# Differential attention, feed-forward, gated convolution and mixture-of-experts stages in sequence

A Trainium2 kernel in raw Bass, and a series of changes to it. Each change is traced through the code, then its result is given.

The kernel runs its stages one function at a time, passing activations through DRAM tensors such as `parts`, `values`, `heads`, `x2` and `x3`. Inside a stage each engine has its own instruction stream and steps through groups of 512 tokens, heads or batches with `turns`, which peels the first and last turns around a hardware loop. Semaphore counts order the engines, and `Chain` counts a vector instruction's dependence on earlier vector instructions. In `experts`, each of 16 groups visits 18 experts: the tensor engine makes the hidden layer and, in `down`, two output tiles per `yp` tensor, the scalar engine applies Silu, and the vector engine gates and sums into `ya`. The bank `tp[1]` serves both the transposes of `xn` and the two halves of the bias product, guarded by `be_ready` and `be_read`.

## The inputs

The reference program's inputs, by name, type and shape:

~~~text
L0_attn_x: float32 [8, 1024, 256]
L0_attn_Wq1: float32 [256, 256]
L0_attn_Wq2: float32 [256, 256]
L0_attn_Wk1: float32 [256, 256]
L0_attn_Wk2: float32 [256, 256]
L0_attn_Wv: float32 [256, 512]
L0_attn_Wo: float32 [512, 256]
L0_attn_lq1: float32 [16, 16]
L0_attn_lk1: float32 [16, 16]
L0_attn_lq2: float32 [16, 16]
L0_attn_lk2: float32 [16, 16]
L0_ffn_W1: float32 [1024, 256]
L0_ffn_b1: float32 [1024]
L0_ffn_W2: float32 [256, 1024]
L0_ffn_b2: float32 [256]
L1_attn_W1: float32 [256, 512]
L1_attn_b1: float32 [512]
L1_attn_W2: float32 [256, 256]
L1_attn_b2: float32 [256]
L1_attn_conv_shared_weight: float32 [16, 15]
L1_ffn_gate_w: float32 [16, 256]
L1_ffn_gate_b: float32 [16]
L1_ffn_We1: float32 [16, 256, 128]
L1_ffn_be1: float32 [16, 128]
L1_ffn_We2: float32 [16, 128, 256]
L1_ffn_be2: float32 [16, 256]
L1_ffn_We3: float32 [16, 256, 128]
L1_ffn_be3: float32 [16, 128]
L1_ffn_ws1: float32 [256, 256]
L1_ffn_bs1: float32 [256]
L1_ffn_ws2: float32 [256, 256]
L1_ffn_bs2: float32 [256]
L1_ffn_ws3: float32 [256, 256]
L1_ffn_bs3: float32 [256]
~~~

## The kernel

This version passes the check below. Parts that the changes do not touch are left out, as marked.

~~~python
import math
from contextlib import ExitStack
import concourse.bass as bass
from concourse import mybir
F32, BF16 = mybir.dt.float32, mybir.dt.bfloat16
ALU, ACT, AX = mybir.AluOpType, mybir.ActivationFunctionType, mybir.AxisListType
P = 128
B, S, E = 8, 1024, 256
H, D = 16, 16
VD = 2 * D
VC = VD + 1
EC = E // P
GT = 4
GN = GT * P
G = B * S // GN
GB = S // GN
SB = S // P
MATS = 4
FF = 4 * E
FM = FF // P
K = 15
PAD = K // 2
NE, NG, INTER, NSH = 16, 4, 128, 2
NX = NE + NSH
EPG = NE // NG
EPS = 1e-5
LAM_INIT = 0.8 - 0.6 * math.exp(-0.3 * (12 - 1))
MASKED = -1e30
BIG = 1e30
class Chain:
    def __init__(self, eng, sem, per_turn=0):
        self.eng, self.sem, self.per, self.base, self.n = eng, sem, per_turn, 0, 0
    def turn(self, g):
        assert self.n in (0, self.per), (self.n, self.per)
        self.base, self.n = g * self.per, 0
    def mark(self, ins):
        ins.then_inc(self.sem, 1)
        self.n += 1
    def wait(self):
        self.eng.wait_ge(self.sem, self.base + self.n)
    def link(self, ins):
        self.mark(ins)
        self.wait()
def at(ap, g):
    one = ap[g:g + 1] if isinstance(g, int) else ap[bass.ds(g, 1)]
    names = [f"d{n}" for n in range(len(ap.shape) - 1)]
    return one.rearrange(f"a {' '.join(names)} -> (a {names[0]}) {' '.join(names[1:])}")
def turns(eng, n, unroll, body):
    for r in range(unroll):
        body(r, 0, r, unroll)
    with eng.Fori(1, n // unroll - 1) as i:
        for r in range(unroll):
            body(i * unroll + r, i, r, unroll)
    i = n // unroll - 1
    for r in range(unroll):
        body(i * unroll + r, i, r, unroll - 1 - r)
def wait_pos(eng, sem, value):
    if not isinstance(value, int) or value > 0:
        eng.wait_ge(sem, value)
def wait_apart(eng, go, sem, value):
    if not isinstance(value, int):
        value = eng.snap(value)
    eng.wait_ge(go, 1)
    eng.wait_ge(sem, value)
class Mem:
    def __init__(self, nc, ctx, tag):
        self.nc, self.ctx, self.tag = nc, ctx, tag
    def sb(self, name, shape, dt=F32):
        return self.ctx.enter_context(self.nc.sbuf_tensor(f"{self.tag}_{name}", shape, dt))
    def ps(self, name, shape=(P, 512)):
        return self.ctx.enter_context(self.nc.psum_tensor(f"{self.tag}_{name}", list(shape), F32))
    def sem(self, name):
        return self.nc.semaphore(f"{self.tag}_{name}").__enter__()
    def sems(self, name, n):
        return [self.sem(f"{name}{i}") for i in range(n)]
def mean_var(v, chain, go, src, stats, mv, tiles):
    for t in range(tiles):
        chain.mark(v.bn_stats(stats[:, t, :], src(t)))
    wait_apart(v, go, chain.sem, chain.base + chain.n)
    for t in range(tiles):
        chain.mark(v.bn_aggr(mv[:, t, :], stats[:, t, :]))
    chain.wait()
def bcast(ap, shape):
    return ap.to_broadcast(shape)
def prepare(nc, m, I, C):
    with ExitStack() as ctx:
        t = Mem(nc, ctx, "pre")
        wload, small = t.sem("wload"), t.sem("small")
# ... lines 89 to 101 left out
        def _(sp):
# ... lines 103 to 113 left out
            for name in ("xw1", "xw3"):
                we, ws = {"xw1": ("We1", "ws1"), "xw3": ("We3", "ws3")}[name]
                for c in range(EC):
                    sp.dma_start(C[name][:, c, 0:NE], I[we].rearrange("e (c p) n -> c p e n", p=P)[c]).then_inc(C["s_moe"], 16)
                    sp.dma_start(C[name][:, c, NE:NX], I[ws].rearrange("(c p) (x n) -> c p x n", p=P, x=NSH)[c]).then_inc(C["s_moe"], 16)
                    n0 += 2
            sp.dma_start(C["xw2"][:, 0:NE], I["We2"].rearrange("e p n -> p e n")).then_inc(C["s_moe"], 16)
            sp.dma_start(C["xw2"][:, NE:NX], I["ws2"].rearrange("(x p) n -> p x n", p=P)).then_inc(C["s_moe"], 16)
            sp.dma_start(C["xb1"][:], I["xb1"]).then_inc(C["s_moe"], 16)
            sp.dma_start(C["xb3"][:], I["xb3"]).then_inc(C["s_moe"], 16)
            sp.dma_start(C["xb2"][:], I["be2"]).then_inc(C["s_moe"], 16)
            sp.dma_start(C["bs2"][:], I["bs2"].partition_broadcast(P)).then_inc(C["s_moe"], 16)
            sp.dma_start(C["gw"][:], I["gw"].rearrange("(c p) e -> p c e", p=P)).then_inc(C["s_moe"], 16)
# ... lines 127 to 158 left out
        def _(pe):
            pe.wait_ge(vec, 3)
            nc.tensor.matmul(psum[:, 0:2], ones[:], part[:], start=True, stop=True).then_inc(tot, 1)
        @block.scalar
        def _(act):
# ... lines 164 to 202 left out
def project(nc, I, C, x_in, parts, values):
    with ExitStack() as ctx:
# ... lines 205 to 220 left out
        NQ = MATS * EC
# ... lines 222 to 229 left out
            def body(g, i, r, left):
                if left >= 2:
                    sp.wait_ge(xn_ready, g + 1)
                    sp.dma_start(x[:, r], at(xg, g + 2)).then_inc(x_loaded[r], 16)
                for n in range(NQ):
                    sp.wait_ge(parts_ready, g * NQ + n + 1)
                    sp.dma_start(part_dst(i, r, n), pt[:, n % 4]).then_inc(part_stored[n % 4], 16)
                sp.wait_ge(v_copied, g * GT + GT + 2)
                sp.dma_start(value_dst(i, r), vs[:, r].rearrange("p h t v -> p h (t v)")).then_inc(v_stored[r], 16)
# ... lines 239 to 262 left out
            def pre(g, r):
                st.turn(g)
                v.wait_ge(x_loaded[r], pre_load(g))
                mean_var(v, st, C["go"], lambda t: x[:, r, t], stats, mv, GT)
                v.tensor_scalar(var[:], mv[:, :, 1], EPS, None, ALU.add).then_inc(var_ready, 1)
                v.wait_ge(rstd_ready, g + 1)
                for t in range(GT):
                    ins = v.tensor_scalar(xn[:, t], x[:, r, t], mv[:, t, 0:1], rstd[:, t:t + 1], ALU.subtract, ALU.mult)
                ins.then_inc(xn_ready, 1)
# ... lines 272 to 274 left out
            def body(g, i, r, left):
                sp_.turn(g)
                for n in range(NQ):
                    if n == 4 and left:
                        loads["n"] = 16 * (i + 1 + r)
                        pre(g + 1, (r + 1) % 2)
                    v.wait_ge(hi_ready, g * NQ + n + 1)
                    v.tensor_tensor(rest[:, n % 2], qk[n % 4][:], pt[:, n % 4, 0], ALU.subtract).then_inc(qk_split, 1)
                    v.wait_ge(qk_split, g * NQ + n + 1 + 4)
                    sp_.link(v.tensor_copy(pt[:, n % 4, 1], rest[:, n % 2]))
                    v.tensor_tensor(pt[:, n % 4, 2], rest[:, n % 2], pt[:, n % 4, 1], ALU.subtract).then_inc(parts_ready, 1)
# ... lines 286 to 300 left out
            def body(g, i, r, left):
                for n in range(NQ):
                    act.wait_ge(qk_ready, g * NQ + n + 1)
                    act.wait_ge(part_stored[n % 4], 16 * (g * (NQ // 4) + n // 4 + 1))
                    act.activation(pt[:, n % 4, 0], qk[n % 4][:], ACT.Copy).then_inc(hi_ready, 1)
                if left:
                    xt_copy(g + 1, (r + 1) % 2)
                act.wait_ge(v_stored[r], 16 * (i + 1))
                for t in range(GT):
                    act.wait_ge(v_ready, g * GT + t + 1)
                    act.activation(vs[:, r, :, t, 0:VD], vp[t % 2][:].rearrange("p (h v) -> p h v", h=H),
                                   ACT.Copy).then_inc(v_copied, 1)
# ... lines 313 to 323 left out
            def body(g, i, r, left):
                pe.wait_ge(xt_ready, (g + 1) * EC)
                for n in range(NQ):
                    pe.wait_ge(qk_split, g * NQ + n + 1)
                    for c in range(EC):
                        ins = nc.tensor.matmul(qk[n % 4][:], C["wqk"][:, n // EC, c, n % EC * P:(n % EC + 1) * P],
                                               xt[:, r, c], start=(c == 0), stop=(c == EC - 1))
                    ins.then_inc(qk_ready, 1)
                if left:
                    transposes(g + 1)
                for t in range(GT):
                    pe.wait_ge(v_copied, g * GT + t + 1)
                    for c in range(EC):
                        ins = nc.tensor.matmul(vp[t % 2][:], xt[:, r, c, t * P:(t + 1) * P], C["wv"][:, c],
                                               start=(c == 0), stop=(c == EC - 1))
                    ins.then_inc(v_ready, 1)
            transposes(0)
            turns(pe, G, 2, body)
def attend(nc, I, C, parts, values, heads):
    PAIRS = [(0, 0), (0, 1), (1, 0), (1, 1), (0, 2), (2, 0)]
    KR = len(PAIRS) * D
    SL = 4
    T = B * H
    HB = GN // P
    SCALE = 1.0 / math.sqrt(D)
    MB = 64
    OW = MB + VC
    ST = [(half, j, mp, max(0, j - HB * half) * P) for half in (1, 0) for j in range(HB * (half + 1)) for mp in range(2)]
    NST = len(ST)
    at_st = {(half, j): n for n, (half, j, mp, off) in enumerate(ST) if mp}
    NSEL = 2 * 2 * HB
    ITEMS = [(mp, i) for mp in range(2) for k in range(HB) for i in (HB + k, k)]
    NI = len(ITEMS)
    ITEM_AT = [0, 2, 4, 6, 8, 10, 12, 14, 16, 18, 19, 20, 21, 22, 23, 23]
    LAG = 5
# ... lines 359 to 361 left out
    with ExitStack() as ctx:
# ... lines 363 to 384 left out
        LOADS = 16 * (2 * len(PAIRS) + 1)
        PLACED = 16 * 3
# ... lines 387 to 403 left out
            def body(t, i, r, left):
                if left >= 1:
                    place(t + 1, (r + 1) % SL)
                if left >= 3:
                    wait_pos(sp, pv_done[0], t)
                    load(t + 3, (r + 3) % SL)
                if not isinstance(t, int) or t:
                    store(t - 1, (r - 1) % 2)
# ... lines 412 to 420 left out
        def _(pe):
# ... lines 422 to 439 left out
            def pv(t, s, half, j):
                last = HB * (half + 1) - 1
                if j == 0:
                    wait_pos(pe, o_copied[half], t)
                pe.wait_ge(exp_done, t * NST + at_st[half, j] + 1)
                off = max(0, j - HB * half) * P
                if j >= HB * half:
# ... lines 447 to 460 left out
            def body(t, i, r, left):
                s, s1, s2 = r, (r - 1) % SL, (r + 2) % SL
                first = isinstance(t, int) and t == 0
                pe.wait_ge(max_placed[s], PLACED * (i + 1))
                if left >= 2:
                    pe.wait_ge(loaded[s2], LOADS * (i + 1 + (r >= 2)))
                for n in range(NST):
                    scores(t, s, n)
                    if n == 0 and left >= 1:
                        wait_pos(pe, ot_read, 2 * (t - 1))
                        max_rows(t + 1)
                    if not first and n == END1_AT:
                        end(t - 1, 1, left >= 1)
                    if not first and n in PV0_AT:
                        pv(t - 1, s1, 0, PV0_AT[n])
                    if not first and n == END0_AT:
                        end(t - 1, 0, False)
                    if n in PV1_AT:
                        pv(t, s, 1, PV1_AT[n])
                    if left >= 2:
                        for k in range(NI):
                            if ITEM_AT[k] == n:
                                max_item(t + 2, s2, k)
# ... lines 484 to 498 left out
        def _(act):
# ... lines 500 to 503 left out
            def body(t, i, r, left):
                for n, (half, j, mp, off) in enumerate(ST):
                    if j == 0 and mp == 0:
                        wait_pos(act, pv_done[half], t)
                    act.wait_ge(st_ready, t * NST + n + 1)
                    act.activation(pr[half][:, mp, j, off:GN], stp[n % 2][:, off:GN], ACT.Exp, scale=SCALE).then_inc(exp_done, 1)
                    if n == COPY0_AT and not (isinstance(t, int) and t == 0):
                        copy_o(t - 1, 0)
                copy_o(t, 1)
            COPY0_AT = 7
            turns(act, T, SL, body)
            copy_o(T - 1, 0)
        @block.gpsimd
        def _(pool):
            pool.memset(ops[KR:KR + 3, :, :, :].rearrange("p s m n -> p (s m n)"), 1.0).then_inc(ones_set, 1)
            def body(t, i, r, left):
                for n, (half, j, mp, off) in enumerate(ST):
                    if j >= HB * half:
                        wait_apart(pool, ones_set, exp_done, t * NST + n + 1)
                        d = pr[half][:, mp, j, off:off + P]
                        pool.affine_select(out=d, in_=d, compare_op=ALU.is_ge, fill=0.0, base=0,
                                           pattern=[[1, P]], channel_multiplier=-1).then_inc(masked, 1)
            turns(pool, T, SL, body)
        @block.vector
        def _(v):
            for half in range(2):
                v.memset(op[half][32:64, :], 0.0).then_inc(rows_set, 1)
            mc = Chain(v, mt_chain, 3)
# ... lines 532 to 537 left out
            def max_parts(t, s, uses):
                mc.turn(t)
                v.wait_ge(mt_ready, t + 1)
                v.tensor_scalar(mneg[:, 0], tp[0:2 * SB, 0:P], -1.0, None, ALU.mult).then_inc(mt_read, 1)
                v.wait_ge(mt_read, t + 1)
                if not isinstance(uses, int) or uses:
# ... lines 544 to 561 left out
            def body(t, i, r, left):
                if left >= 1:
                    max_parts(t + 1, r, i + 1)
                for n in range(NI):
                    if left >= 2:
                        reduce_item(t + 2, n)
                    if n in NORM_AT and not (isinstance(t, int) and t == 0):
                        norm(t - 1, (r - 1) % 2, 2 * i + (r - 1) // 2, NORM_AT[n])
            NORM_AT = {1: 1, 6: 0}
# ... lines 571 to 579 left out
    def __init__(self, m, C):
        self.asked, self.told, self.C = m.sem("var_ready"), m.sem("rstd_ready"), C
# ... lines 582 to 587 left out
def merge_and_ffn(nc, I, C, heads, x_in, x_out):
    HC = H * VD // P
    with ExitStack() as ctx:
# ... lines 591 to 611 left out
        NTP = HC + EC
# ... lines 613 to 618 left out
            def body(g, i, r, left):
                sp.wait_ge(x1_ready, g + 1)
                if left >= 2:
                    load(g + 2, i + 1, r)
                sp.wait_ge(out_ready, g + 1)
                sp.dma_start(at(og, g), xo[:, r]).then_inc(x_stored[r], 16)
# ... lines 625 to 635 left out
            def body(g, i, r, left):
                if left:
                    serve_a(3 + 4 * g)
                power.serve(nc, pool, var[:], rstd[:], 3 + 4 * g + (3 if left else 0))
# ... lines 640 to 642 left out
        def _(pe):
            pe.wait_ge(C["s_ffn"], 48)
            def transposed(src, n):
                pass
            def merge(g, base):
                pe.wait_ge(on_ready, g + 1)
                for c in range(HC):
                    wait_pos(pe, tp_copied, base + c - 1)
                    for t in range(GT):
                        ins = nc.tensor.transpose(tp[c % 2][:, t * P:(t + 1) * P], on[:, t, c * P:(c + 1) * P], C["ident"][:])
                    ins.then_inc(tp_ready, 1)
                for t in range(GT):
                    pe.wait_ge(tp_copied, base + HC)
                    if t % 2 == 0:
                        wait_pos(pe, ya_read, g)
# ... lines 658 to 660 left out
                    ins.then_inc(ya_ready, 1)
            def turn_x(g, base):
                pe.wait_ge(xn_ready, g + 1)
                for c in range(EC):
                    pe.wait_ge(tp_copied, base + HC + c - 1)
                    for t in range(GT):
                        ins = nc.tensor.transpose(tp[c % 2][:, t * P:(t + 1) * P], xn[:, t, c * P:(c + 1) * P], C["ident"][:])
                    ins.then_inc(tp_ready, 1)
            def body(g, i, r, left):
                pe.wait_ge(tp_copied, (g + 1) * NTP)
                for n in range(FM):
                    pe.wait_ge(gelu_done, g * FM + n + 1)
                    for c in range(EC):
                        ins = nc.tensor.matmul(hp[n % 2][:], C["w1t"][:, c, n * P:(n + 1) * P], xt[:, c], start=(c == 0), stop=(c == EC - 1))
                    ins.then_inc(hid_ready, 1)
                if left:
                    merge(g + 1, (g + 1) * NTP)
                pe.wait_ge(gelu_done, (g + 1) * FM + 2)
                for t in range(GT):
                    if t % 2 == 0:
                        wait_pos(pe, yo_read, 2 * g - 1 + t // 2)
                    for n in range(FM):
                        ins = nc.tensor.matmul(yo[t // 2][:, t % 2 * E:(t % 2 + 1) * E], ht[:, n, t * P:(t + 1) * P],
                                               C["w2t"][:, n], start=(n == 0), stop=(n == FM - 1))
                    ins.then_inc(yo_ready, 1)
                if left:
                    turn_x(g + 1, (g + 1) * NTP)
# ... lines 688 to 691 left out
        def _(act):
            act.sem_inc(gelu_done, 2)
            def group(g, base):
                act.wait_ge(centred, g + 1)
                act.activation(sq[:], xc[:], ACT.Square).then_inc(squared, 1)
                for c in range(HC):
                    act.wait_ge(tp_ready, base + c + 1)
                    act.activation(mt[:, c], tp[c % 2][:], ACT.Copy).then_inc(tp_copied, 1)
            def x_group(base):
                for c in range(EC):
                    act.wait_ge(tp_ready, base + HC + c + 1)
                    act.activation(xt[:, c], tp[c % 2][:], ACT.Copy).then_inc(tp_copied, 1)
            def body(g, i, r, left):
                for n in range(FM):
                    act.wait_ge(hid_ready, g * FM + n + 1)
                    act.activation(ht[:, n], hp[n % 2][:], ACT.Gelu, bias=C["b1"][:, n:n + 1]).then_inc(gelu_done, 1)
                    if n == FM // 2 and left:
                        act.wait_ge(centred, g + 2)
                        act.activation(sq[:], xc[:], ACT.Square).then_inc(squared, 1)
                if left:
                    for c in range(HC):
                        act.wait_ge(tp_ready, (g + 1) * NTP + c + 1)
                        act.activation(mt[:, c], tp[c % 2][:], ACT.Copy).then_inc(tp_copied, 1)
                    x_group((g + 1) * NTP)
            group(0, 0)
            x_group(0)
            turns(act, G, 2, body)
        @block.vector
        def _(v):
            for r in range(2):
                v.sem_inc(x_stored[r], 16)
            hch, ach, bch, cch = Chain(v, hc, 4), Chain(v, s1, 3 * GT - 1), Chain(v, s2, 2 * GT), Chain(v, s3, 2 * GT + GT)
            def head_norm(g, r, uses, k):
                hch.turn(g)
                v.wait_ge(h_loaded[r], 16 * uses)
                src = os_[:, r].rearrange("p h t v -> p (h t) v")
                shape = [P, H * GT, VD]
                hch.link(v.tensor_reduce(hm[:], src, AX.X, ALU.add))
                hch.link(v.tensor_scalar(hm[:], hm[:], 1.0 / VD, None, ALU.mult))
                v.tensor_tensor(xc[:], src, bcast(hm[:].unsqueeze(2), shape), ALU.subtract).then_inc(centred, 1)
                v.wait_ge(squared, g + 1)
                hch.link(v.tensor_reduce(hv[:], sq[:], AX.X, ALU.add))
                power.ask(v, v.tensor_scalar(hv[:], hv[:], 1.0 / VD, EPS, ALU.mult, ALU.add), k)
                hch.link(v.tensor_scalar(hr[:], hr[:], 1.0 - LAM_INIT, None, ALU.mult))
                dst = on[:].rearrange("p t (h v) -> p h t v", h=H)
                hrv = hr[:].rearrange("p (h t) -> p h t", h=H)
                for t in range(GT):
                    ins = v.tensor_tensor(dst[:, :, t], xc[:].rearrange("p (h t) v -> p h t v", h=H)[:, :, t],
                                          bcast(hrv[:, :, t:t + 1], [P, H, VD]), ALU.mult)
                ins.then_inc(on_ready, 1)
            def merged(g, r, uses, k):
                ach.turn(g)
                bch.turn(g)
                v.wait_ge(ya_ready, (g + 1) * GT)
                y = lambda t: ya[t // 2][:, t % 2 * E:(t % 2 + 1) * E]
                mean_var(v, ach, C["go"], y, stats, mv, GT)
                power.ask(v, v.tensor_scalar(var[:], mv[:, :, 1], EPS, None, ALU.add), k)
                for t in range(GT):
                    ins = v.tensor_scalar(yn[:, t], y(t), mv[:, t, 0:1], rstd[:, t:t + 1], ALU.subtract, ALU.mult)
                    if t == GT - 1:
                        ins.then_inc(ya_read, 1)
                    else:
                        ach.mark(ins)
                v.wait_ge(ya_read, g + 1)
                v.wait_ge(x_loaded[r], 16 * uses)
                v.tensor_tensor(x1[:, r], xs[:, r], yn[:], ALU.add).then_inc(x1_ready, 1)
                v.wait_ge(x1_ready, g + 1)
                mean_var(v, bch, C["go"], lambda t: x1[:, r, t], stats, mv, GT)
                power.ask(v, v.tensor_scalar(var[:], mv[:, :, 1], EPS, None, ALU.add), k + 1)
                for t in range(GT):
                    ins = v.tensor_scalar(xn[:, t], x1[:, r, t], mv[:, t, 0:1], rstd[:, t:t + 1], ALU.subtract, ALU.mult)
                ins.then_inc(xn_ready, 1)
            def finish(g, i, r, k):
                cch.turn(g)
                wait_pos(v, out_ready, g)
                for n in range(2):
                    v.wait_ge(yo_ready, g * GT + 2 * n + 2)
                    v.tensor_tensor(yb[:, 2 * n:2 * n + 2], yo[n][:].rearrange("p (t e) -> p t e", t=2),
                                    bcast(C["b2"][:].unsqueeze(1), [P, 2, E]), ALU.add).then_inc(yo_read, 1)
                v.wait_ge(yo_read, 2 * g + 2)
                mean_var(v, cch, C["go"], lambda t: yb[:, t], stats, mv, GT)
                power.ask(v, v.tensor_scalar(var[:], mv[:, :, 1], EPS, None, ALU.add), k)
                for t in range(GT):
                    cch.mark(v.tensor_scalar(yb[:, t], yb[:, t], mv[:, t, 0:1], rstd[:, t:t + 1], ALU.subtract, ALU.mult))
                v.wait_ge(x_stored[r], 16 * (i + 1))
                cch.wait()
                v.tensor_tensor(xo[:, r], x1[:, r], yb[:], ALU.add).then_inc(out_ready, 1)
            def body(g, i, r, left):
                if left:
                    head_norm(g + 1, (r + 1) % 2, i + 1 + r, 3 + 4 * g)
                    merged(g + 1, (r + 1) % 2, i + 1 + r, 3 + 4 * g + 1)
                finish(g, i, r, 3 + 4 * g + (3 if left else 0))
# ... lines 784 to 786 left out
def convolve(nc, I, C, x_in, x_out):
    NT = 5
    TILES = [(c, h) for c in range(EC) for h in range(GB)]
    NTL = len(TILES)
    with ExitStack() as ctx:
# ... lines 792 to 812 left out
        def _(sp):
            def body(b, i, r, left):
                sp.wait_ge(out_ready, b + 1)
                sp.dma_start(at(og, b), xo[:, r]).then_inc(x_stored[r], 16)
                if left >= 2:
                    sp.dma_start(xs[:, r], at(xg, b + 2)).then_inc(x_loaded[r], 16)
# ... lines 819 to 825 left out
            def body(b, i, r, left):
                if left:
                    power.serve(nc, pool, var[:], rstd[:], 1 + 2 * b)
                power.serve(nc, pool, var[:], rstd[:], 1 + 2 * b + (1 if left else 0))
# ... lines 830 to 832 left out
        def _(pe):
            pe.wait_ge(C["s_conv"], 64)
            pe.wait_ge(edges, 2 + EC * NT)
            def gates(b):
                pe.wait_ge(xn_ready, b + 1)
                for n, (c, h) in enumerate(TILES):
                    wait_pos(pe, tp_copied, b * NTL + n - 1)
                    for t in range(GT):
                        ins = nc.tensor.transpose(tp[n % 2][:, t * P:(t + 1) * P], xn[:, h * GT + t, c * P:(c + 1) * P], C["ident"][:])
                    ins.then_inc(tp_ready, 1)
                pe.wait_ge(tp_copied, (b + 1) * NTL)
                for n, (c, h) in enumerate(TILES):
                    for dst, ready, read, col in ((gpp, g_ready, sig_done, E), (ap, a_ready, glu_done, 0)):
                        wait_pos(pe, read, b * NTL + n)
                        for k in range(EC):
                            ins = nc.tensor.matmul(dst[:], C["cw1"][:, k, col + c * P:col + (c + 1) * P],
                                                   xt[:, k, h * GN:(h + 1) * GN], start=(k == 0), stop=(k == EC - 1))
                        ins.then_inc(ready, 1)
            def body(b, i, r, left):
                pe.wait_ge(glu_done, (b + 1) * NTL)
                for n, (c, h) in enumerate(TILES):
                    wait_pos(pe, taps_read, b * NTL + n - 1)
                    for k in range(NT):
                        ins = nc.tensor.matmul(tap[n % 2][:], dg[:, c, k], gp[:, c, h * GN + k:(h + 1) * GN + k],
                                               start=(k == 0), stop=(k == NT - 1))
                    ins.then_inc(taps_ready, 1)
                if left:
                    gates(b + 1)
                pe.wait_ge(acc_ready, (b + 1) * NTL)
                for t in range(SB):
                    if t % 2 == 0:
                        wait_pos(pe, yo_read, b * (SB // 2) + t // 2 - 1)
                    for c in range(EC):
                        ins = nc.tensor.matmul(yo[t // 2 % 2][:, t % 2 * E:(t % 2 + 1) * E], acc[:, c, t * P:(t + 1) * P],
                                               C["cw2"][:, c], start=(c == 0), stop=(c == EC - 1))
                    ins.then_inc(yo_ready, 1)
# ... lines 869 to 871 left out
        def _(act):
            def gates(b):
                for n, (c, h) in enumerate(TILES):
                    act.wait_ge(tp_ready, b * NTL + n + 1)
                    act.activation(xt[:, c, h * GN:(h + 1) * GN], tp[n % 2][:], ACT.Copy).then_inc(tp_copied, 1)
                wait_pos(act, glu_done, b * NTL)
                for n, (c, h) in enumerate(TILES):
                    act.wait_ge(g_ready, b * NTL + n + 1)
                    act.activation(sg[:, c, h * GN:(h + 1) * GN], gpp[:], ACT.Sigmoid, bias=C["cb1"][:, EC + c:EC + c + 1])\
                        .then_inc(sig_done, 1)
# ... lines 882 to 884 left out
        def _(v):
            for r in range(2):
                v.sem_inc(x_stored[r], 16)
            v.wait_ge(C["s_conv"], 64)
            v.memset(gp[:, :, 0:PAD], 0.0).then_inc(edges, 1)
            v.memset(gp[:, :, PAD + S:], 0.0).then_inc(edges, 1)
            for c in range(EC):
                for k in range(NT):
                    v.tensor_scalar(dg[:, c, k], C["ident"][:], C["filt"][:, c, k:k + 1], None, ALU.mult).then_inc(edges, 1)
            v.wait_ge(edges, 2 + EC * NT)
            pch, tch, ych = Chain(v, s1, 2 * SB), Chain(v, s2, (K - NT - 2) * NTL), Chain(v, s3, 3 * SB)
            def pre(b, r, uses, k):
                pch.turn(b)
                v.wait_ge(x_loaded[r], 16 * uses)
                mean_var(v, pch, C["go"], lambda t: xs[:, r, t], stats, mv, SB)
                power.ask(v, v.tensor_scalar(var[:], mv[:, :, 1], EPS, None, ALU.add), k)
                for t in range(SB):
                    ins = v.tensor_scalar(xn[:, t], xs[:, r, t], mv[:, t, 0:1], rstd[:, t:t + 1], ALU.subtract, ALU.mult)
                ins.then_inc(xn_ready, 1)
            def glu(b):
                wait_pos(v, acc_ready, b * NTL)
                for n, (c, h) in enumerate(TILES):
                    v.wait_ge(a_ready, b * NTL + n + 1)
                    v.wait_ge(sig_done, b * NTL + n + 1)
                    v.scalar_tensor_tensor(out=gp[:, c, PAD + h * GN:PAD + (h + 1) * GN], in0=ap[:], scalar=C["cb1"][:, c:c + 1],
                                           in1=sg[:, c, h * GN:(h + 1) * GN], op0=ALU.add, op1=ALU.mult).then_inc(glu_done, 1)
            def body(b, i, r, left):
                if left:
                    pre(b + 1, (r + 1) % 2, i + 1 + r, 1 + 2 * b)
                tch.turn(b)
                v.wait_ge(glu_done, (b + 1) * NTL)
                for k in range(NT, K):
                    for n, (c, h) in enumerate(TILES):
                        a = acc[:, c, h * GN:(h + 1) * GN]
                        if k == NT:
                            v.wait_ge(taps_ready, b * NTL + n + 1)
                        elif k == NT + 1:
                            v.wait_ge(taps_read, b * NTL + n + 1)
                        else:
                            v.wait_ge(s2, tch.base + (k - NT - 2) * NTL + n + 1)
                        ins = v.scalar_tensor_tensor(out=a, in0=gp[:, c, h * GN + k:(h + 1) * GN + k],
                                                     scalar=C["filt"][:, c, k:k + 1], in1=tap[n % 2][:] if k == NT else a,
                                                     op0=ALU.mult, op1=ALU.add)
                        if k == NT:
                            ins.then_inc(taps_read, 1)
                        elif k == K - 1:
                            ins.then_inc(acc_ready, 1)
                        else:
                            tch.mark(ins)
                if left:
                    glu(b + 1)
                ych.turn(b)
                wait_pos(v, out_ready, b)
                for n in range(SB // 2):
                    v.wait_ge(yo_ready, b * SB + 2 * n + 2)
                    v.tensor_tensor(yb[:, 2 * n:2 * n + 2], yo[n % 2][:].rearrange("p (t e) -> p t e", t=2),
                                    bcast(C["cb2"][:].unsqueeze(1), [P, 2, E]), ALU.add).then_inc(yo_read, 1)
                v.wait_ge(yo_read, (b + 1) * (SB // 2))
                mean_var(v, ych, C["go"], lambda t: yb[:, t], stats, mv, SB)
                power.ask(v, v.tensor_scalar(var[:], mv[:, :, 1], EPS, None, ALU.add), 1 + 2 * b + (1 if left else 0))
                for t in range(SB):
                    ych.mark(v.tensor_scalar(yb[:, t], yb[:, t], mv[:, t, 0:1], rstd[:, t:t + 1], ALU.subtract, ALU.mult))
                v.wait_ge(x_stored[r], 16 * (i + 1))
                ych.wait()
                v.tensor_tensor(xo[:, r], xs[:, r], yb[:], ALU.add).then_inc(out_ready, 1)
            pre(0, 0, 1, 0)
            glu(0)
            turns(v, B, 2, body)
def experts(nc, I, C, x_in, x_out):
    NEXT_AT = 9
    with ExitStack() as ctx:
# ... lines 956 to 981 left out
        def _(sp):
            def body(g, i, r, left):
                sp.wait_ge(out_ready, g + 1)
                sp.dma_start(at(og, g), xo[:, r]).then_inc(x_stored[r], 16)
                if left >= 2:
                    sp.dma_start(xs[:, r], at(xg, g + 2)).then_inc(x_loaded[r], 16)
# ... lines 988 to 993 left out
        def _(pool):
            pool.memset(comb[:, :, :, NE:NX].rearrange("p s t e -> p (s t) e"), 1.0).then_inc(c18, 1)
            def body(g, i, r, left):
                if left:
                    power.serve(nc, pool, var[:], rstd[:], 1 + 2 * g)
                power.serve(nc, pool, var[:], rstd[:], 1 + 2 * g + (1 if left else 0))
            power.serve(nc, pool, var[:], rstd[:], 0)
            turns(pool, G, 2, body)
        @block.tensor
        def _(pe):
            pe.wait_ge(C["s_moe"], C["n_moe"])
            def inputs(g, r):
                pe.wait_ge(xn_ready, g + 1)
                wait_pos(pe, be_read, 2 * g)
                for c in range(EC):
                    for t in range(GT):
                        ins = nc.tensor.transpose(tp[c][:, t * P:(t + 1) * P], xn[:, t, c * P:(c + 1) * P], C["ident"][:])
                    ins.then_inc(tp_ready, 1)
                pe.wait_ge(xt_ready, (g + 1) * EC)
                for t in range(GT):
                    for c in range(EC):
                        ins = nc.tensor.matmul(tp[0][:, t * NE:(t + 1) * NE], xt[:, r, c, t * P:(t + 1) * P], C["gw"][:, c],
                                               start=(c == 0), stop=(c == EC - 1))
                ins.then_inc(lg_ready, 1)
# ... lines 1018 to 1028 left out
                    ins.then_inc(ready, 1)
            def down(g, x):
                n = g * NX + x
                pe.wait_ge(h_done, n + 1)
                for t in range(GT):
                    if t % 2 == 0:
                        wait_pos(pe, y_read, GT * n - 2 + t)
                    nc.tensor.matmul(yp[t // 2][:, t % 2 * E:(t % 2 + 1) * E], hh[:, x % 2, t * P:(t + 1) * P],
                                     C["xw2"][:, x], start=True, stop=True).then_inc(y_ready, 1)
            def biases(g, r, n):
                pe.wait_ge(ct_copied, g + 1)
                if n:
                    pe.wait_ge(be_read, 2 * g + 1)
                for t in (2 * n, 2 * n + 1):
                    ins = nc.tensor.matmul(tp[1][:, t % 2 * E:(t % 2 + 1) * E], combt[:, r, t * P:(t + 1) * P], C["xb2"][:],
                                           start=True, stop=True)
                ins.then_inc(be_ready, 1)
            def body(g, i, r, left):
                pe.wait_ge(xt_ready, (g + 1) * EC)
                for x in range(NX):
                    hidden(g, r, x)
                    if x == 1:
                        routing(g, r)
                    if x in (3, 5):
                        biases(g, r, (x - 3) // 2)
                    if x:
                        down(g, x - 1)
                    if x == NEXT_AT and left:
                        inputs(g + 1, (r + 1) % 2)
                down(g, NX - 1)
            inputs(0, 0)
            turns(pe, G, 2, body)
        @block.scalar
        def _(act):
            def inputs(g, r):
                for c in range(EC):
                    act.wait_ge(tp_ready, g * EC + c + 1)
                    act.activation(xt[:, r, c], tp[c][:], ACT.Copy).then_inc(xt_ready, 1)
            def exps(g):
                act.wait_ge(lg_shift, g + 1)
                act.activation(ex[:], lg[:], ACT.Exp).then_inc(exp_done, 1)
            def body(g, i, r, left):
                for x in range(NX):
                    n = g * NX + x
                    act.wait_ge(h1_ready, n + 1)
                    wait_pos(act, h_done, n - 1)
                    act.activation(si[:, x % 2], h1[x % 2][:], ACT.Silu, bias=C["xb1"][:, x:x + 1]).then_inc(silu_done, 1)
                    if x == 1:
                        act.wait_ge(ct_ready, g + 1)
                        act.activation(combt[:, r], tp[0][0:NE, :], ACT.Copy).then_inc(ct_copied, 1)
                    if x == NEXT_AT and left:
                        inputs(g + 1, (r + 1) % 2)
                    if x == NEXT_AT + 2 and left:
                        exps(g + 1)
# ... lines 1083 to 1086 left out
        def _(v):
# ... lines 1088 to 1091 left out
            def pre(g, r, uses, k):
                pch.turn(g)
                v.wait_ge(x_loaded[r], 16 * uses)
                mean_var(v, pch, C["go"], lambda t: xs[:, r, t], stats, mv, GT)
                power.ask(v, v.tensor_scalar(var[:], mv[:, :, 1], EPS, None, ALU.add), k)
                for t in range(GT):
                    ins = v.tensor_scalar(xn[:, t], xs[:, r, t], mv[:, t, 0:1], rstd[:, t:t + 1], ALU.subtract, ALU.mult)
                ins.then_inc(xn_ready, 1)
# ... lines 1100 to 1105 left out
            def route(g, r):
                v.wait_ge(exp_done, g + 1)
                T3 = [P, GT, NE]
                rc.link(v.tensor_reduce(sm[:], ex[:], AX.X, ALU.add))
# ... lines 1110 to 1133 left out
            def gate(g, x):
                n = g * NX + x
                v.wait_ge(h3_ready, n + 1)
                v.wait_ge(silu_done, n + 1)
                wait_pos(v, y_ready, GT * (n - 1))
                v.scalar_tensor_tensor(out=hh[:, x % 2], in0=h3[x % 2][:], scalar=C["xb3"][:, x:x + 1], in1=si[:, x % 2],
                                       op0=ALU.add, op1=ALU.mult).then_inc(h_done, 1)
            def add(g, r, x):
                n = g * NX + x
                if x == 0:
                    wait_pos(v, out_ready, g)
                for t in range(GT):
                    if t % 2 == 0:
                        v.wait_ge(y_ready, GT * n + t + 2)
                    if x:
                        v.wait_ge(y_read, GT * (n - 1) + t + 1)
                    v.scalar_tensor_tensor(out=ya[:, t], in0=yp[t // 2][:, t % 2 * E:(t % 2 + 1) * E],
                                           scalar=comb[:, r, t, x:x + 1], in1=C["bs2"][:] if x == 0 else ya[:, t],
                                           op0=ALU.mult, op1=ALU.add).then_inc(y_read, 1)
            def body(g, i, r, left):
                v.wait_ge(comb_ready, g + 1)
                for x in range(NX):
                    gate(g, x)
                    if x:
                        add(g, r, x - 1)
                    if x in (4, 6):
                        n = (x - 4) // 2
                        v.wait_ge(be_ready, 2 * g + n + 1)
                        v.wait_ge(y_read, GT * (g * NX + x))
                        v.tensor_tensor(ya[:, 2 * n:2 * n + 2], ya[:, 2 * n:2 * n + 2],
                                        tp[1][:].rearrange("p (t e) -> p t e", t=2), ALU.add).then_inc(be_read, 1)
                        v.wait_ge(be_read, 2 * g + n + 1)
                    if x == 5 and left:
                        pre(g + 1, (r + 1) % 2, i + 1 + r, 1 + 2 * g)
                    if x == NEXT_AT + 1 and left:
                        shift(g + 1)
                    if x == NEXT_AT + 3 and left:
                        route(g + 1, (r + 1) % 2)
                add(g, r, NX - 1)
                v.wait_ge(y_read, GT * NX * (g + 1))
                ych.turn(g)
                mean_var(v, ych, C["go"], lambda t: ya[:, t], stats, mv, GT)
# ... lines 1176 to 1178 left out
                v.wait_ge(x_stored[r], 16 * (i + 1))
                ych.wait()
                v.tensor_tensor(xo[:, r], xs[:, r], yb[:], ALU.add).then_inc(out_ready, 1)
            pre(0, 0, 1, 0)
            shift(0)
            route(0, 0)
            turns(v, G, 2, body)
def program(nc, I, out):
    with ExitStack() as ctx:
        m = Mem(nc, ctx, "c")
        C = {
# ... lines 1190 to 1201 left out
        parts = nc.dram_tensor("parts", (3, MATS, B * E, S), BF16, kind="Internal").ap()
        values = nc.dram_tensor("values", (B * H, P, SB * VC), F32, kind="Internal").ap()
        heads = nc.dram_tensor("heads", (B * H, P, SB * VD), F32, kind="Internal").ap()
# ... lines 1205 to 1207 left out
        x2 = nc.dram_tensor("x2", (B * S, E), F32, kind="Internal").ap()
        x3 = nc.dram_tensor("x3", (B * S, E), F32, kind="Internal").ap()
# ... lines 1210 to 1231 left out
def kernel(**inputs):
# ... lines 1233 to 1237 left out
    for name, a in layouts({k: np.asarray(v) for k, v in inputs.items()}).items():
        arrays[f"in_{name}"] = np.ascontiguousarray(a)
        aps[name] = nc.dram_tensor(f"in_{name}", a.shape, mybir.dt.from_np(a.dtype), kind="ExternalInput").ap()
    out = nc.dram_tensor("out_x", (B * S, E), F32, kind="ExternalOutput").ap()
# ... lines 1242 to 1245 left out
~~~

## The check

Each version is built for the chip and then run in the instruction-level simulator with its race detector on. The run must end, and the outputs must be finite and agree with the reference within bounds. A version can fail by a data race (a PSUM bank conflict among them), a semaphore race, a deadlock, NaN or inf, wrong values, a read of memory that it has not written, or a refusal by the build. The simulator fills memory that was never written with NaN and refuses most reads of bytes that still belong to an earlier tile.

## Change 1, to the kernel above

~~~diff
--- before.py
+++ after.py
@@ -57,11 +57,6 @@
 def wait_pos(eng, sem, value):
     if not isinstance(value, int) or value > 0:
         eng.wait_ge(sem, value)
-def wait_apart(eng, go, sem, value):
-    if not isinstance(value, int):
-        value = eng.snap(value)
-    eng.wait_ge(go, 1)
-    eng.wait_ge(sem, value)
 class Mem:
     def __init__(self, nc, ctx, tag):
         self.nc, self.ctx, self.tag = nc, ctx, tag
@@ -76,7 +71,8 @@
 def mean_var(v, chain, go, src, stats, mv, tiles):
     for t in range(tiles):
         chain.mark(v.bn_stats(stats[:, t, :], src(t)))
-    wait_apart(v, go, chain.sem, chain.base + chain.n)
+    v.wait_ge(go, 1)
+    chain.wait()
     for t in range(tiles):
         chain.mark(v.bn_aggr(mv[:, t, :], stats[:, t, :]))
     chain.wait()
@@ -519,7 +515,8 @@
             def body(t, i, r, left):
                 for n, (half, j, mp, off) in enumerate(ST):
                     if j >= HB * half:
-                        wait_apart(pool, ones_set, exp_done, t * NST + n + 1)
+                        pool.wait_ge(ones_set, 1)
+                        pool.wait_ge(exp_done, t * NST + n + 1)
                         d = pr[half][:, mp, j, off:off + P]
                         pool.affine_select(out=d, in_=d, compare_op=ALU.is_ge, fill=0.0, base=0,
                                            pattern=[[1, P]], channel_multiplier=-1).then_inc(masked, 1)
@@ -1156,13 +1153,13 @@
                     gate(g, x)
                     if x:
                         add(g, r, x - 1)
-                    if x in (4, 6):
-                        n = (x - 4) // 2
-                        v.wait_ge(be_ready, 2 * g + n + 1)
-                        v.wait_ge(y_read, GT * (g * NX + x))
-                        v.tensor_tensor(ya[:, 2 * n:2 * n + 2], ya[:, 2 * n:2 * n + 2],
-                                        tp[1][:].rearrange("p (t e) -> p t e", t=2), ALU.add).then_inc(be_read, 1)
-                        v.wait_ge(be_read, 2 * g + n + 1)
+                    if x == 4:
+                        for n in range(2):
+                            v.wait_ge(be_ready, 2 * g + n + 1)
+                            v.wait_ge(y_read, GT * (g * NX + 4))
+                            v.tensor_tensor(ya[:, 2 * n:2 * n + 2], ya[:, 2 * n:2 * n + 2],
+                                            tp[1][:].rearrange("p (t e) -> p t e", t=2), ALU.add).then_inc(be_read, 1)
+                        v.wait_ge(be_read, 2 * g + 2)
                     if x == 5 and left:
                         pre(g + 1, (r + 1) % 2, i + 1 + r, 1 + 2 * g)
                     if x == NEXT_AT + 1 and left:
~~~

The change removes `wait_apart`, writing its two waits inline without `snap`, and makes the vector engine add both bias halves into `ya` at `x == 4`. Two things are to be checked: whether the tensor engine can reach `biases` at `x == 5` while the vector engine waits on `be_ready` at `x == 4`, and whether the inline waits on `chain.sem` and `exp_done` require the same counts as before.

At `x == 4` the vector engine waits for `be_ready` at 2g+1, which `biases(g, r, 0)` at `x == 3` gives without needing any bias read. Its first `tensor_tensor` raises `be_read` to 2g+1, and only then does it wait for 2g+2. On the tensor engine `down(g, 3)` needs `h_done` from `gate(g, 3)` and `y_read` through expert 2's sums, all issued earlier on the vector queue. Expert 5 reuses `h1[1]` and `h3[1]`, last read for expert 3, whose gate is also issued. `biases(g, r, 1)` therefore finds its 2g+1 and refills `tp[1]` after the first read. No circle forms, and `v.wait_ge(be_read, 2 * g + 2)` puts both sums ahead of `add(g, r, 4)`.

`chain.wait()` waits for `self.base + self.n`, the sum `wait_apart` was given after the same `tiles` marks. The pool line still asks for `t * NST + n + 1`. Both keep their one-time wait in front, and other printed lines, such as `pe.wait_ge(h_done, n + 1)`, pass loop expressions without `snap`. The counts that these two inline waits require are unchanged.

Verdict: it passes the check.

Result: the version passed the check.

## Change 2, on top of change 1

~~~diff
--- before.py
+++ after.py
@@ -1140,8 +1140,7 @@
                 if x == 0:
                     wait_pos(v, out_ready, g)
                 for t in range(GT):
-                    if t % 2 == 0:
-                        v.wait_ge(y_ready, GT * n + t + 2)
+                    v.wait_ge(y_ready, GT * n + t + 1)
                     if x:
                         v.wait_ge(y_read, GT * (n - 1) + t + 1)
                     v.scalar_tensor_tensor(out=ya[:, t], in0=yp[t // 2][:, t % 2 * E:(t % 2 + 1) * E],
~~~

In `experts`, `add` now waits on `y_ready` once for each token tile instead of once for each pair of tiles that share a `yp` tensor. Two things are to be checked: whether each read of one half of `yp[t // 2]` is kept apart from the matmul that writes its other half, and whether the `y_read` wait in `down` still protects each `yp` half from being overwritten before it is read.

In `down` the matmuls for `t` 0 and 1 write columns 0 to 255 and 256 to 511 of `yp[0]`, and each raises `y_ready` by 1. The only wait inside that loop stands under `if t % 2 == 0`, so the second matmul follows the first freely. The two halves are 512 fp32 columns, 2,048 bytes, one bank. `add` now asks for `GT * n + t + 1`: for group 0, expert 0, `t == 0` that is 1, which the first matmul alone meets. The vector engine then reads one half over 128 partitions while nothing orders the matmul that writes the other half. The Trainium skill's PSUM page says two engines on one bank and quadrant collide even at disjoint columns, and the hardware does not arbitrate.

Before `t == 0`, `down` waits for `y_read` at 4n-2, the preceding expert's two sums from `yp[0]`; before `t == 2` it waits for 4n. No half is overwritten unread. That wait says nothing about the pair within one expert, so the first `add` is a data race.

Verdict: it fails with a data race.

Result: the version failed with a data race.

~~~text
PsumBankConflict: PSUM bank conflict (core 0): DVE READ(moe_y0) and the earlier PE WRITE(moe_y0) both use PSUM bank 4, partitions 0-31, and nothing orders them: the earlier instruction is PE instruction #14911 and engine DVE is only synchronized with PE instructions through #14910. Two engines may not access one 2048-byte PSUM bank within the same 32-partition quadrant at the same time, reads included and whether or not their bytes overlap (here partitions 0-127 on PE and 0-127 on DVE): the bank is one single-ported RAM per partition and the hardware does not arbitrate. On trn2 the NEFF runs to completion and NRT reports TRAINIUM_NC_ERROR_TYPE_PSUM_COLLISION (NRT_EXEC_COMPLETED_WITH_ERR, code 1004), a colliding read can return corrupted data and a colliding Activation or DVE write is mostly dropped; measured for every pairing of a PE write, an Activation read or write and a DVE read or write in one block, clean across quadrants and across banks. Order the two with a semaphore wait, or put them on different banks. (neuron-cc's scheduler fences such pairs, in a pass concourse does not run; Tile serializes the accesses to each PSUM bank.)
[cut]
~~~

## Change 3, on top of change 1

~~~diff
--- before.py
+++ after.py
@@ -717,7 +717,7 @@
         def _(v):
             for r in range(2):
                 v.sem_inc(x_stored[r], 16)
-            hch, ach, bch, cch = Chain(v, hc, 4), Chain(v, s1, 3 * GT - 1), Chain(v, s2, 2 * GT), Chain(v, s3, 2 * GT + GT)
+            hch, ach, bch, cch = Chain(v, hc, 5), Chain(v, s1, 2 * GT + GT), Chain(v, s2, 2 * GT), Chain(v, s3, 2 * GT + GT)
             def head_norm(g, r, uses, k):
                 hch.turn(g)
                 v.wait_ge(h_loaded[r], 16 * uses)
@@ -736,6 +736,8 @@
                     ins = v.tensor_tensor(dst[:, :, t], xc[:].rearrange("p (h t) v -> p h t v", h=H)[:, :, t],
                                           bcast(hrv[:, :, t:t + 1], [P, H, VD]), ALU.mult)
                 ins.then_inc(on_ready, 1)
+                hch.n += 1
+                v.sem_inc(hc, 1)
             def merged(g, r, uses, k):
                 ach.turn(g)
                 bch.turn(g)
@@ -749,6 +751,8 @@
                         ins.then_inc(ya_read, 1)
                     else:
                         ach.mark(ins)
+                ach.n += 1
+                v.sem_inc(s1, 1)
                 v.wait_ge(ya_read, g + 1)
                 v.wait_ge(x_loaded[r], 16 * uses)
                 v.tensor_tensor(x1[:, r], xs[:, r], yn[:], ALU.add).then_inc(x1_ready, 1)
@@ -760,7 +764,6 @@
                 ins.then_inc(xn_ready, 1)
             def finish(g, i, r, k):
                 cch.turn(g)
-                wait_pos(v, out_ready, g)
                 for n in range(2):
                     v.wait_ge(yo_ready, g * GT + 2 * n + 2)
                     v.tensor_tensor(yb[:, 2 * n:2 * n + 2], yo[n][:].rearrange("p (t e) -> p t e", t=2),
@@ -889,7 +892,7 @@
                 for k in range(NT):
                     v.tensor_scalar(dg[:, c, k], C["ident"][:], C["filt"][:, c, k:k + 1], None, ALU.mult).then_inc(edges, 1)
             v.wait_ge(edges, 2 + EC * NT)
-            pch, tch, ych = Chain(v, s1, 2 * SB), Chain(v, s2, (K - NT - 2) * NTL), Chain(v, s3, 3 * SB)
+            pch, tch, ych = Chain(v, s1, 2 * SB), Chain(v, s2, (K - NT - 1) * NTL), Chain(v, s3, 3 * SB)
             def pre(b, r, uses, k):
                 pch.turn(b)
                 v.wait_ge(x_loaded[r], 16 * uses)
@@ -899,7 +902,6 @@
                     ins = v.tensor_scalar(xn[:, t], xs[:, r, t], mv[:, t, 0:1], rstd[:, t:t + 1], ALU.subtract, ALU.mult)
                 ins.then_inc(xn_ready, 1)
             def glu(b):
-                wait_pos(v, acc_ready, b * NTL)
                 for n, (c, h) in enumerate(TILES):
                     v.wait_ge(a_ready, b * NTL + n + 1)
                     v.wait_ge(sig_done, b * NTL + n + 1)
@@ -918,7 +920,7 @@
                         elif k == NT + 1:
                             v.wait_ge(taps_read, b * NTL + n + 1)
                         else:
-                            v.wait_ge(s2, tch.base + (k - NT - 2) * NTL + n + 1)
+                            v.wait_ge(s2, tch.base + tch.n - NTL + 1)
                         ins = v.scalar_tensor_tensor(out=a, in0=gp[:, c, h * GN + k:(h + 1) * GN + k],
                                                      scalar=C["filt"][:, c, k:k + 1], in1=tap[n % 2][:] if k == NT else a,
                                                      op0=ALU.mult, op1=ALU.add)
@@ -928,10 +930,11 @@
                             ins.then_inc(acc_ready, 1)
                         else:
                             tch.mark(ins)
+                tch.n += NTL
+                v.sem_inc(s2, NTL)
                 if left:
                     glu(b + 1)
                 ych.turn(b)
-                wait_pos(v, out_ready, b)
                 for n in range(SB // 2):
                     v.wait_ge(yo_ready, b * SB + 2 * n + 2)
                     v.tensor_tensor(yb[:, 2 * n:2 * n + 2], yo[n % 2][:].rearrange("p (t e) -> p t e", t=2),
@@ -1001,7 +1004,7 @@
             pe.wait_ge(C["s_moe"], C["n_moe"])
             def inputs(g, r):
                 pe.wait_ge(xn_ready, g + 1)
-                wait_pos(pe, be_read, 2 * g)
+                wait_pos(pe, be_read, g)
                 for c in range(EC):
                     for t in range(GT):
                         ins = nc.tensor.transpose(tp[c][:, t * P:(t + 1) * P], xn[:, t, c * P:(c + 1) * P], C["ident"][:])
@@ -1032,22 +1035,23 @@
                         wait_pos(pe, y_read, GT * n - 2 + t)
                     nc.tensor.matmul(yp[t // 2][:, t % 2 * E:(t % 2 + 1) * E], hh[:, x % 2, t * P:(t + 1) * P],
                                      C["xw2"][:, x], start=True, stop=True).then_inc(y_ready, 1)
-            def biases(g, r, n):
+            def biases(g, r):
                 pe.wait_ge(ct_copied, g + 1)
-                if n:
-                    pe.wait_ge(be_read, 2 * g + 1)
-                for t in (2 * n, 2 * n + 1):
-                    ins = nc.tensor.matmul(tp[1][:, t % 2 * E:(t % 2 + 1) * E], combt[:, r, t * P:(t + 1) * P], C["xb2"][:],
-                                           start=True, stop=True)
-                ins.then_inc(be_ready, 1)
+                for n in range(2):
+                    if n:
+                        pe.wait_ge(be_read, 2 * g + 1)
+                    for t in (2 * n, 2 * n + 1):
+                        ins = nc.tensor.matmul(tp[1][:, t % 2 * E:(t % 2 + 1) * E], combt[:, r, t * P:(t + 1) * P], C["xb2"][:],
+                                               start=True, stop=True)
+                    ins.then_inc(be_ready, 1)
             def body(g, i, r, left):
                 pe.wait_ge(xt_ready, (g + 1) * EC)
                 for x in range(NX):
                     hidden(g, r, x)
                     if x == 1:
                         routing(g, r)
-                    if x in (3, 5):
-                        biases(g, r, (x - 3) // 2)
+                    if x == 3:
+                        biases(g, r)
                     if x:
                         down(g, x - 1)
                     if x == NEXT_AT and left:
@@ -1137,11 +1141,8 @@
                                        op0=ALU.add, op1=ALU.mult).then_inc(h_done, 1)
             def add(g, r, x):
                 n = g * NX + x
-                if x == 0:
-                    wait_pos(v, out_ready, g)
-                for t in range(GT):
-                    if t % 2 == 0:
-                        v.wait_ge(y_ready, GT * n + t + 2)
+                for t in range(GT):
+                    v.wait_ge(y_ready, GT * n + t + 1)
                     if x:
                         v.wait_ge(y_read, GT * (n - 1) + t + 1)
                     v.scalar_tensor_tensor(out=ya[:, t], in0=yp[t // 2][:, t % 2 * E:(t % 2 + 1) * E],
~~~

The change pads three chain counts with `sem_inc`, rewrites the `s2` wait, drops `out_ready` and `acc_ready` waits, loosens `be_read`, issues both bias halves at `x == 3`, and waits on `y_ready` per tile. Two things are to be checked: whether every `s2` wait through `k == K - 1` covers the same `acc` slice's previous write, and whether `be_read` can reach `2 * g + 1` while `biases` waits.

`tch.n` stops at 32 after `k == 13`, so with `NTL` 4 the `s2` count is 29 above the base for all of `k == 14`; slices 1 to 3 need 30 to 32. In `experts`, `biases` waits for `be_read` ahead of `down(g, 2)`, while the vector engine must pass `add(g, r, 2)`, which needs that `down`, before its bias adds: a circle. Per-tile `y_ready` also admits reads beside a matmul in the same bank. All three lie in `convolve` and `experts`, the stages defined after `merge_and_ffn`.

There `finish(14)` ends with `v.tensor_tensor(xo[:, r], x1[:, r], yb[:], ALU.add)`, which reads `yb` and raises only `out_ready`. `finish` no longer waits on `out_ready`. In group 15 `left` is 0, so no `head_norm` or `merged`, with their chain waits, comes between. The remaining wait, `yo_ready` at 15·4+2 = 62, depends on matmuls held by `yo_read` at 29, an earlier add of group 14. The skill's VectorE page calls the drain between ops no data-visibility fence. The new write of `yb` races with that read.

Verdict: it fails with a data race.

Result: the version failed with a data race.

~~~text
RaceCondition: Single-core race (core 0)
WRITE(ffn_yb) without proper synchronization with prior op READ(ffn_yb) which is DVE instruction #5428, but this WRITE is only synchronized with DVE instructions through #5427.
Prior Instruction I-9000 : DVE TensorTensor wait:S[ffn_s3]>=180 out=[dt.float32@ffn_xo_set:[[2048, 128], [1, 1024]]] in=[dt.float32@ffn_x1_set:[[2048, 128], [1, 1024]], dt.float32@ffn_yb_set:[[1024, 128], [1, 1024]]] op=AluOpType.add  update:S[ffn_out_ready]++1
Current Instruction I-9002 : DVE TensorTensor wait:S[ffn_yo_ready]>=62 out=[dt.float32@ffn_yb_set:[[1024, 128], [1, 512]]] in=[dt.float32@ffn_yo0_set:[[512, 128], [1, 512]], dt.float32@c_b2_set:[[256, 128], [0, 2], [1, 256]]] op=AluOpType.add  update:S[ffn_yo_read]++1
~~~

## Change 4, on top of change 1

~~~diff
--- before.py
+++ after.py
@@ -717,7 +717,7 @@
         def _(v):
             for r in range(2):
                 v.sem_inc(x_stored[r], 16)
-            hch, ach, bch, cch = Chain(v, hc, 4), Chain(v, s1, 3 * GT - 1), Chain(v, s2, 2 * GT), Chain(v, s3, 2 * GT + GT)
+            hch, ach, bch, cch = Chain(v, hc, 5), Chain(v, s1, 2 * GT + GT), Chain(v, s2, 2 * GT), Chain(v, s3, 2 * GT + GT)
             def head_norm(g, r, uses, k):
                 hch.turn(g)
                 v.wait_ge(h_loaded[r], 16 * uses)
@@ -736,6 +736,8 @@
                     ins = v.tensor_tensor(dst[:, :, t], xc[:].rearrange("p (h t) v -> p h t v", h=H)[:, :, t],
                                           bcast(hrv[:, :, t:t + 1], [P, H, VD]), ALU.mult)
                 ins.then_inc(on_ready, 1)
+                hch.n += 1
+                v.sem_inc(hc, 1)
             def merged(g, r, uses, k):
                 ach.turn(g)
                 bch.turn(g)
@@ -749,6 +751,8 @@
                         ins.then_inc(ya_read, 1)
                     else:
                         ach.mark(ins)
+                ach.n += 1
+                v.sem_inc(s1, 1)
                 v.wait_ge(ya_read, g + 1)
                 v.wait_ge(x_loaded[r], 16 * uses)
                 v.tensor_tensor(x1[:, r], xs[:, r], yn[:], ALU.add).then_inc(x1_ready, 1)
@@ -889,7 +893,7 @@
                 for k in range(NT):
                     v.tensor_scalar(dg[:, c, k], C["ident"][:], C["filt"][:, c, k:k + 1], None, ALU.mult).then_inc(edges, 1)
             v.wait_ge(edges, 2 + EC * NT)
-            pch, tch, ych = Chain(v, s1, 2 * SB), Chain(v, s2, (K - NT - 2) * NTL), Chain(v, s3, 3 * SB)
+            pch, tch, ych = Chain(v, s1, 2 * SB), Chain(v, s2, (K - NT - 1) * NTL), Chain(v, s3, 3 * SB)
             def pre(b, r, uses, k):
                 pch.turn(b)
                 v.wait_ge(x_loaded[r], 16 * uses)
@@ -899,7 +903,6 @@
                     ins = v.tensor_scalar(xn[:, t], xs[:, r, t], mv[:, t, 0:1], rstd[:, t:t + 1], ALU.subtract, ALU.mult)
                 ins.then_inc(xn_ready, 1)
             def glu(b):
-                wait_pos(v, acc_ready, b * NTL)
                 for n, (c, h) in enumerate(TILES):
                     v.wait_ge(a_ready, b * NTL + n + 1)
                     v.wait_ge(sig_done, b * NTL + n + 1)
@@ -918,7 +921,7 @@
                         elif k == NT + 1:
                             v.wait_ge(taps_read, b * NTL + n + 1)
                         else:
-                            v.wait_ge(s2, tch.base + (k - NT - 2) * NTL + n + 1)
+                            v.wait_ge(s2, tch.base + tch.n - NTL + 1)
                         ins = v.scalar_tensor_tensor(out=a, in0=gp[:, c, h * GN + k:(h + 1) * GN + k],
                                                      scalar=C["filt"][:, c, k:k + 1], in1=tap[n % 2][:] if k == NT else a,
                                                      op0=ALU.mult, op1=ALU.add)
@@ -928,6 +931,8 @@
                             ins.then_inc(acc_ready, 1)
                         else:
                             tch.mark(ins)
+                tch.n += NTL
+                v.sem_inc(s2, NTL)
                 if left:
                     glu(b + 1)
                 ych.turn(b)
@@ -1001,7 +1006,7 @@
             pe.wait_ge(C["s_moe"], C["n_moe"])
             def inputs(g, r):
                 pe.wait_ge(xn_ready, g + 1)
-                wait_pos(pe, be_read, 2 * g)
+                wait_pos(pe, be_read, g)
                 for c in range(EC):
                     for t in range(GT):
                         ins = nc.tensor.transpose(tp[c][:, t * P:(t + 1) * P], xn[:, t, c * P:(c + 1) * P], C["ident"][:])
@@ -1140,8 +1145,7 @@
                 if x == 0:
                     wait_pos(v, out_ready, g)
                 for t in range(GT):
-                    if t % 2 == 0:
-                        v.wait_ge(y_ready, GT * n + t + 2)
+                    v.wait_ge(y_ready, GT * n + t + 1)
                     if x:
                         v.wait_ge(y_read, GT * (n - 1) + t + 1)
                     v.scalar_tensor_tensor(out=ya[:, t], in0=yp[t // 2][:, t % 2 * E:(t % 2 + 1) * E],
~~~

The change pads the `hc`, `s1` and `s2` counts with `sem_inc`, rewrites the `s2` wait, drops the `acc_ready` wait in `glu`, loosens `be_read`, and waits on `y_ready` per tile. Two things are to be checked: whether every `s2` wait through `k == K - 1` covers the same `acc` slice's previous write, and whether `add` reads `yp[t // 2]` only while no matmul writes that bank.

Marks on `s2` come from `k` 6 to 13, four each. While they continue, `tch.n` is 4(k-6)+n, so the count is base + 4(k-7)+n+1, exactly the slice's previous write. At `k == K - 1` the instruction raises `acc_ready` and no longer calls `tch.mark`, so `tch.n` stays 32 and every `n` waits for base + 29. In batch 0, `n == 1` reads `acc[:, 0, 512:1024]`, whose last write is mark 30; 29 covers only `n == 0`. The read is unordered, and `v.sem_inc(s2, NTL)` comes after the loop. Three vector ops stand between the two, and the skill's VectorE page found one enough to remove a stale read, so what is surely broken here is the race detector's rule; harm on the chip is not shown.

In `add`, `t == 0` asks for 4n+1 while the matmul for `t == 1` may be writing the other half of the same bank, a second fault. It lies in `experts`, defined after `convolve`. `glu` without `acc_ready` also rewrites `gp` unordered, but only after this loop. The race at `k == 14` is met first.

Verdict: it fails with a data race.

Result: the version failed with a data race.

~~~text
RaceCondition: Single-core race (core 0)
READ(cnv_acc) without proper synchronization with prior op WRITE(cnv_acc) which is DVE instruction #5544, but this READ is only synchronized with DVE instructions through #5543.
Prior Instruction I-10037 : DVE TensorScalarPtr wait:S[cnv_s2]>=26 out=[dt.float32@cnv_acc_set+512:[[2048, 128], [1, 512]]] in=[dt.float32@cnv_gp_set+525:[[2076, 128], [1, 512]], dt.float32@c_filt_set+13:[[30, 128], [1, 1]], dt.float32@cnv_acc_set+512:[[2048, 128], [1, 512]]] op0=AluOpType.mult reverse0=False op1=AluOpType.add reverse1=False apply_transpose=False is_tensor_scalar_addr=False is_scalar_tensor_tensor=True is_tensor_tensor_scan=False negate_second_output=False  update:S[cnv_s2]++1
[cut]
~~~

## Change 5, on top of change 1

~~~diff
--- before.py
+++ after.py
@@ -57,6 +57,14 @@
 def wait_pos(eng, sem, value):
     if not isinstance(value, int) or value > 0:
         eng.wait_ge(sem, value)
+def wait_apart(eng, go, sem, value):
+    if isinstance(value, int):
+        eng.wait_ge(sem, value)
+        return
+    with eng.register() as count:
+        eng.reg_mov(count, value)
+        eng.wait_ge(go, 1)
+        eng.wait_ge(sem, count)
 class Mem:
     def __init__(self, nc, ctx, tag):
         self.nc, self.ctx, self.tag = nc, ctx, tag
@@ -71,8 +79,7 @@
 def mean_var(v, chain, go, src, stats, mv, tiles):
     for t in range(tiles):
         chain.mark(v.bn_stats(stats[:, t, :], src(t)))
-    v.wait_ge(go, 1)
-    chain.wait()
+    wait_apart(v, go, chain.sem, chain.base + chain.n)
     for t in range(tiles):
         chain.mark(v.bn_aggr(mv[:, t, :], stats[:, t, :]))
     chain.wait()
@@ -515,8 +522,7 @@
             def body(t, i, r, left):
                 for n, (half, j, mp, off) in enumerate(ST):
                     if j >= HB * half:
-                        pool.wait_ge(ones_set, 1)
-                        pool.wait_ge(exp_done, t * NST + n + 1)
+                        wait_apart(pool, ones_set, exp_done, t * NST + n + 1)
                         d = pr[half][:, mp, j, off:off + P]
                         pool.affine_select(out=d, in_=d, compare_op=ALU.is_ge, fill=0.0, base=0,
                                            pattern=[[1, P]], channel_multiplier=-1).then_inc(masked, 1)
@@ -1001,7 +1007,7 @@
             pe.wait_ge(C["s_moe"], C["n_moe"])
             def inputs(g, r):
                 pe.wait_ge(xn_ready, g + 1)
-                wait_pos(pe, be_read, 2 * g)
+                wait_pos(pe, be_read, g)
                 for c in range(EC):
                     for t in range(GT):
                         ins = nc.tensor.transpose(tp[c][:, t * P:(t + 1) * P], xn[:, t, c * P:(c + 1) * P], C["ident"][:])
~~~

The change brings back `wait_apart` with a register for loop-dependent counts and no `go` wait for integers, and lowers the `be_read` count in `inputs` from `2 * g` to `g`. Two things are to be checked: whether every wait through `wait_apart` holds its engine until the intended count, and whether the transposes into `tp[1]` come after both bias reads of `tp[1]` in the previous group.

For an integer, `wait_apart` issues `eng.wait_ge(sem, value)` with the full count: `chain.base + chain.n` in `mean_var`, `t * NST + n + 1` on the pool engine. What follows needs nothing from the skipped `go`: `bn_aggr` reads `stats`, covered by the chain count, and `affine_select` touches `pr` behind an `exp_done` count that already follows `ones_set`, through the sync engine's wait for it ahead of `place`. For a loop expression, `eng.reg_mov(count, value)` fills the register on the waiting engine, and both waits stand inside the `with` block that owns it. Either path holds the engine to the same count.

`inputs(g + 1, ...)` now asks for `be_read` at g+1, where both bias reads of group g make 2g+2. Its first line waits for `xn_ready` at g+2, raised by `pre(g + 1, ...)` at `x == 5` on the vector engine. That call stands behind `v.wait_ge(be_read, 2 * g + 2)` at `x == 4`, which passes only when both reads of `tp[1]` are complete. The transposes therefore come after both reads, whatever the smaller count allows, and group 0 has no earlier reader.

Verdict: it passes the check.

Result: the version passed the check.

## Change 6, on top of change 1

~~~diff
--- before.py
+++ after.py
@@ -1032,22 +1032,23 @@
                         wait_pos(pe, y_read, GT * n - 2 + t)
                     nc.tensor.matmul(yp[t // 2][:, t % 2 * E:(t % 2 + 1) * E], hh[:, x % 2, t * P:(t + 1) * P],
                                      C["xw2"][:, x], start=True, stop=True).then_inc(y_ready, 1)
-            def biases(g, r, n):
+            def biases(g, r):
                 pe.wait_ge(ct_copied, g + 1)
-                if n:
-                    pe.wait_ge(be_read, 2 * g + 1)
-                for t in (2 * n, 2 * n + 1):
-                    ins = nc.tensor.matmul(tp[1][:, t % 2 * E:(t % 2 + 1) * E], combt[:, r, t * P:(t + 1) * P], C["xb2"][:],
-                                           start=True, stop=True)
-                ins.then_inc(be_ready, 1)
+                for n in range(2):
+                    if n:
+                        pe.wait_ge(be_read, 2 * g + 1)
+                    for t in (2 * n, 2 * n + 1):
+                        ins = nc.tensor.matmul(tp[1][:, t % 2 * E:(t % 2 + 1) * E], combt[:, r, t * P:(t + 1) * P], C["xb2"][:],
+                                               start=True, stop=True)
+                    ins.then_inc(be_ready, 1)
             def body(g, i, r, left):
                 pe.wait_ge(xt_ready, (g + 1) * EC)
                 for x in range(NX):
                     hidden(g, r, x)
                     if x == 1:
                         routing(g, r)
-                    if x in (3, 5):
-                        biases(g, r, (x - 3) // 2)
+                    if x == 3:
+                        biases(g, r)
                     if x:
                         down(g, x - 1)
                     if x == NEXT_AT and left:
~~~

The tensor engine now issues both bias halves in one call to `biases` at `x == 3`, where it used to issue the second at `x == 5`. Two things are to be checked: whether `be_read` can reach `2 * g + 1` while the tensor engine waits inside `biases` ahead of `hidden(g, r, 4)`, and whether the first half in `tp[1]` is read before the second half overwrites it.

In group 0 the tensor engine has run `down(g, 0)` and `down(g, 1)` when it reaches `x == 3`, so `y_ready` can stand at 8. `biases(g, r)` issues the first half, raises `be_ready` to 1, and at `n == 1` waits for `be_read` at 1. `down(g, 2)` stands after that call. On the vector engine `be_read` is raised only at `x == 4`, after `add(g, r, 3)`. Before that, at `x == 3`, comes `add(g, r, 2)`, whose first wait is `y_ready` at 4·2+2 = 10. Counts 9 and 10 come from `down(g, 2)`.

The circle closes: the tensor engine waits for `be_read`, the vector engine cannot raise it before `y_ready` is 10, and the tensor engine cannot raise that before leaving `biases`. `hidden(g, r, 4)` is never issued.

The second half's matmuls stand behind `pe.wait_ge(be_read, 2 * g + 1)`, and that count comes from the `tensor_tensor` reading the first half out of `tp[1]`. No unread half could be overwritten, but those matmuls are never reached: the run deadlocks.

Verdict: it deadlocks.

Result: the version deadlocked.

~~~text
DeadlockException: Deadlock detected!
simulate(): machine quiescent with 17 timeline(s) still parked — deadlock:
  Core 0: DVE waits for PE, PE waits for DVE.
  The program has branches, so an instruction said to be still to come may never run.
  Core 0: DVE is stuck at I-13655 (EventSemaphore, just before kernel.py:1148): moe_y_ready (Sem236) is 8 and must be >= 10. PE I-11307 (Matmult, kernel.py:1033) would add 1, but comes 3 instructions after I-11303, where PE is stuck; 423 more instructions would add to it.
  Core 0: PE is stuck at I-11303 (Matmult, kernel.py:1041): moe_be_read (Sem231) is 0 and must be >= 1. DVE I-13680 (TensorTensor, kernel.py:1161) would add 1, but comes 15 instructions after I-13655, where DVE is stuck; 11 more instructions would add to it.
[cut]
~~~
